# A change to a kernel

A Trainium2 kernel in raw Bass. Each change is traced through the code before it is run; then its result is given, and at the end why.

## The inputs

From the reference program:

~~~python
kernel_name = 'mk_prb_d1_jaxref_r4_9bbe10'
~~~

The reference program's inputs, by name, type and shape:

~~~text
L0_attn_x: float32 [2, 2048, 512]
L0_attn_Wq: float32 [512, 512]
L0_attn_bq: float32 [512]
L0_attn_Wk: float32 [512, 64]
L0_attn_bk: float32 [64]
L0_attn_Wv: float32 [512, 64]
L0_attn_bv: float32 [64]
L0_attn_Wo: float32 [512, 512]
L0_attn_bo: float32 [512]
L0_ffn_gate_w: float32 [512, 8]
L0_ffn_w_gate: float32 [8, 512, 352]
L0_ffn_w_up: float32 [8, 512, 352]
L0_ffn_w_down: float32 [8, 352, 512]
L0_ffn_sw_gate: float32 [512, 704]
L0_ffn_sw_up: float32 [512, 704]
L0_ffn_sw_down: float32 [704, 512]
~~~

## The kernel

This version passes the check below. Parts that the changes do not touch are left out, as marked.

~~~python
from contextlib import ExitStack
import concourse.bass as bass
from concourse import mybir
from concourse.alu_op_type import AluOpType as ALU
ACT = mybir.ActivationFunctionType
AX = mybir.AxisListType
F32 = mybir.dt.float32
F32R = mybir.dt.float32r
BF16 = mybir.dt.bfloat16
I32 = mybir.dt.int32
P = 128
MASKED = -3.0e38
EPS = 1e-5
def layer_kernel(nc, x, Wq, bq, Wk, bk, Wv, bv, Wo, bo, gate_w, w_gate, w_up, w_down,
                 sw_gate, sw_up, sw_down, out):
    B, T, D = x.shape
    E, _, H = w_gate.shape
    HS = sw_gate.shape[1]
    KV = Wk.shape[1]
    DH = 32
    NKV = KV // DH
    TILES = B * T // P
    DK = D // P
    HC = -(-H // P)
# ... lines 25 to 27 left out
    SLOT_TILES = 2 * B * T // P + E
    HG = P // DH
    GROUPS = D // P
    QB = 512
    NQB = T // QB
    KT = T // P
    SCALE = float(DH) ** -0.5
    KROWS = 3 * DH
    QROWS = KROWS + 2
# ... lines 37 to 46 left out
    slot_d = dram("slot_token_scratch", (SLOT_TILES * P, 1), I32)
# ... lines 48 to 55 left out
    def wait(eng, sem, value):
        if not isinstance(value, int) or value > 0:
            eng.wait_ge(sem, value)
    def wait_apart(eng, sem, value, passed):
        if not isinstance(value, int) or value > 0:
            eng.wait_ge(sem, value)
            eng.sem_inc(passed, 1)
    outer = ExitStack()
    with outer:
        def keep(name, shape, dt=F32):
            return outer.enter_context(nc.sbuf_tensor(name, shape, dt))
        ident = keep("ident", [P, P])
        ident16 = keep("ident16", [P, P], BF16)
        below16 = keep("masked_above_diagonal", [P, P], BF16)
        above16 = keep("masked_below_diagonal", [P, P], BF16)
# ... lines 71 to 76 stand in the diff
            def sb(name, shape, dt=F32):
                return ctx.enter_context(nc.sbuf_tensor(name, shape, dt))
            def pb(name, shape, dt=F32):
                return ctx.enter_context(nc.psum_tensor(name, shape, dt))
            def sem(name):
                return ctx.enter_context(nc.semaphore(name))
            raw_in = sb("raw_in", [P, DK, C_END])
            raw_gu = sb("raw_gu", [P, DK, 2 * HS])
            raw_dn = sb("raw_dn", [P, SC, D])
            in_h, in_l = sb("in_h", [P, DK, C_END], F32R), sb("in_l", [P, DK, C_END], F32R)
            gu_h, gu_l = sb("gu_h", [P, DK, 2 * HS], F32R), sb("gu_l", [P, DK, 2 * HS], F32R)
# ... lines 88 to 95 left out
            seed = sb("seed", [P, 1], I32)
            newton = sb("newton", [P, 3, 3])
            xn = sb("xn", [P, D])
            xT_h, xT_l = sb("xT_h", [P, DK, P], F32R), sb("xT_l", [P, DK, P], F32R)
            q_sb = sb("q_sb", [P, D])
# ... lines 101 to 109 stand in the diff
            p_x = pb("p_x", [P, DK, P])
            p_q = pb("p_q", [P, D])
# ... lines 112 to 114 left out
            p_g, p_u = p_gu[:, 0:2, 0:HS // 2], p_gu[:, 2:4, 0:HS // 2]
# ... lines 116 to 121 left out
            x_loaded, xr_loaded, xr_ready = sem("x_loaded"), sem("xr_loaded"), sem("xr_ready")
            ln_step, xn_done = sem("ln_step"), sem("xn_done")
# ... lines 124 to 137 stand in the diff
                    body(t)
                body(TILES - 2)
# ... lines 140 to 209 left out
            def _(act):
                act.wait_ge(w_loaded[0], 64)
                act.activation(in_h[:], raw_in[:], ACT.Copy).then_inc(w_hi, 1)
                def xT_hi(t):
                    act.wait_ge(xT_done, t + 1)
                    wait(act, qkv_done, t)
                    wait(act, gu_done, t)
                    act.activation(xT_h[:], p_x[:], ACT.Copy).then_inc(xTh_done, 1)
                xT_hi(0)
                act.wait_ge(w_loaded[1], 32)
                act.activation(gu_h[:], raw_gu[:], ACT.Copy).then_inc(w_hi, 1)
                act.wait_ge(w_loaded[2], 32)
                act.activation(dn_h[:, 0:SC - 1, :], raw_dn[:, 0:SC - 1, :], ACT.Copy).then_inc(w_hi, 1)
                act.activation(dn_h[0:S_REST, SC - 1, :], raw_dn[0:S_REST, SC - 1, :], ACT.Copy).then_inc(w_hi, 1)
                def body(t):
                    before, here, after = has(t)
                    if before:
                        act.wait_ge(hT_done, t)
                        act.activation(hT_h[:], p_hT[:, 0:SC, :], ACT.Copy).then_inc(hTh_done, 1)
# ... lines 229 to 236 stand in the diff
                    if after:
                        xT_hi(t + 1)
                steps(act, body)
            @block.vector
            def _(dve):
                def normalise(t):
                    base = LN_STEPS * t
                    n = 0
                    def done(ins):
                        nonlocal n
                        n += 1
                        ins.then_inc(ln_step, 1)
                        dve.wait_ge(ln_step, base + n)
                    dve.wait_ge(x_loaded, 16 * (t + 1))
                    done(dve.bn_stats(stats[:], xs[:]))
                    dve.sem_inc(passed, 1)
                    done(dve.bn_aggr(mean_var[:], stats[:]))
                    done(dve.tensor_scalar_add(ve[:], mean_var[:, 1:2], EPS))
                    done(dve.tensor_scalar(seed[:], ve[:].bitcast(I32), 1, None, ALU.logical_shift_right))
                    done(dve.tensor_scalar(seed[:], seed[:], -1.0, float(0x5F3759DF), ALU.mult, ALU.add))
                    y = seed[:].bitcast(F32)
                    for i in range(3):
                        done(dve.scalar_tensor_tensor(out=newton[:, i, 0:1], in0=y, scalar=y, in1=ve[:],
                                                      op0=ALU.mult, op1=ALU.mult))
                        done(dve.tensor_scalar(newton[:, i, 1:2], newton[:, i, 0:1], -0.5, 1.5, ALU.mult, ALU.add))
                        done(dve.tensor_tensor(newton[:, i, 2:3], newton[:, i, 1:2], y, ALU.mult))
                        y = newton[:, i, 2:3]
                    assert n == LN_STEPS
                    wait(dve, xT_done, t)
                    wait(dve, xn_stored, 16 * t)
                    dve.tensor_scalar(xn[:], xs[:], mean_var[:, 0:1], y, ALU.subtract, ALU.mult).then_inc(xn_done, 1)
# ... lines 268 to 283 left out
                def body(t):
# ... lines 285 to 288 left out
                    if here:
                        dve.wait_ge(qkv_done, t + 1)
                        wait(dve, kT_done, t)
                        dve.tensor_tensor(k_raw[:], p_kv[:, 0:KV].rearrange("p (g d) -> p g d", g=NKV),
                                          bias[:, C_KV:C_KV + KV].rearrange("p (g d) -> p g d", g=NKV),
                                          ALU.add).then_inc(k_split, 1)
                        dve.tensor_tensor(v_all[:, bass.ds(t, 1), :], p_kv[:, KV:2 * KV].unsqueeze(1),
                                          bias[:, C_KV + KV:C_GATE].unsqueeze(1), ALU.add)
                        dve.tensor_copy(logits[:, bass.ds(t, 1), :], p_kv[:, 2 * KV:2 * KV + E].unsqueeze(1))
                        dve.wait_ge(k_split, 4 * t + 1)
                        dve.tensor_copy(k_aug[:, :, 0:DH], k_raw[:]).then_inc(k_split, 1)
                        dve.tensor_copy(k_aug[:, :, DH:2 * DH], k_raw[:]).then_inc(k_split, 1)
                        dve.wait_ge(k_split, 4 * t + 3)
                        dve.tensor_tensor(k_aug[:, :, 2 * DH:3 * DH], k_raw[:], k_aug[:, :, 0:DH],
                                          ALU.subtract).then_inc(k_split, 1)
                        wait(dve, q_stored, 16 * t)
                        dve.tensor_tensor(q_sb[:], p_q[:], bias[:, 0:D], ALU.add).then_inc(qkv_out, 1)
                    if after:
# ... lines 307 to 323 stand in the diff
                        if not (isinstance(t, int) and t < 2):
                            dve.wait_ge(y_stored, 16 * (t - 1))
                        dve.tensor_tensor(y_sb[:], p_dn[:], xr[:], ALU.add).then_inc(y_done, 1)
                steps(dve, body)
            @block.tensor
            def _(pe):
                def product(dst, lhs, rhs, chunks, k_rows=None):
                    n, last = 0, 3 * chunks - 1
                    for c in range(chunks):
                        rows = P if k_rows is None or c < chunks - 1 else k_rows
                        for a, b in ((0, 0), (0, 1), (1, 0)):
                            ins = pe.matmul(dst, lhs[a][0:rows, c, :], rhs[b](c, rows), start=(n == 0),
                                            stop=(n == last))
                            n += 1
                    return ins
                def transpose_x(t):
                    pe.wait_ge(xn_done, t + 1)
                    wait(pe, xTl_done, t)
                    for c in range(DK):
                        ins = pe.transpose(p_x[:, c, :], xn[:, c * P:(c + 1) * P], ident[:])
# ... lines 344 to 348 left out
                def body(t):
# ... lines 350 to 359 left out
                    if before:
                        pe.wait_ge(h_done, t)
                        for c in range(SC):
                            ins = pe.transpose(p_hT[:, c, :], h[:, c * P:(c + 1) * P], ident[:])
                        ins.then_inc(hT_done, 1)
                    if here:
                        if isinstance(t, int) and t == 0:
                            pe.wait_ge(w_lo, 2)
                        for n in range(4):
                            if n == 2:
                                wait(pe, hTl_done, t)
                            ins = product(p_gu[:, n, 0:HS // 2], (xT_h, xT_l),
# ... lines 372 to 374 left out
                        for g in range(NKV):
                            ins = pe.transpose(p_kT[:, g, :], k_aug[:, g, :].bitcast(F32), ident[:])
# ... lines 377 to 387 left out
        with ExitStack() as ctx:
            def sb(name, shape, dt=F32):
                return ctx.enter_context(nc.sbuf_tensor(name, shape, dt))
            def sem(name):
                return ctx.enter_context(nc.semaphore(name))
            rank = sb("rank", [P, E])
            earlier = sb("earlier", [P, P])
# ... lines 395 to 401 stand in the diff
            chosen = sb("chosen", [P, 2, TILES, E])
            both = sb("both", [P, TILES, E])
# ... lines 404 to 407 left out
            cnt = sb("cnt", [P, 4, E])
            cnt_i = sb("cnt_i", [P, 2, E], I32)
# ... lines 410 to 421 stand in the diff
            @block.gpsimd
            def _(pool):
# ... lines 424 to 427 left out
                pool.iota(token[:], [[P, TILES]], base=0, channel_multiplier=1).then_inc(made, 1)
                pool.memset(ones[:], 1.0).then_inc(made, 1)
                pool.memset(zeros[:], 0.0).then_inc(made, 1)
                pool.memset(zero_slots[:], 0).then_inc(made, 1)
                pool.wait_ge(made, 6)
                pool.affine_select(out=earlier[:], in_=ones[:], pattern=[[1, P]], compare_op=ALU.is_gt, fill=0.0,
# ... lines 434 to 445 stand in the diff
                act.activation(score[:], tmp[:], ACT.Exp).then_inc(exp_done, 1)
            @block.tensor
            def _(pe):
# ... lines 449 to 451 left out
                pe.matmul(p_whole[:], ones[:], both[:], start=True, stop=True).then_inc(counted, 1)
            @block.vector
            def _(dve):
                n = 0
                def done(ins):
                    nonlocal n
                    n += 1
                    ins.then_inc(step, 1)
                    dve.wait_ge(step, n)
# ... lines 461 to 483 left out
                done(dve.tensor_tensor(within[:], within[:], p_within[:], ALU.add))
# ... lines 485 to 487 left out
                done(dve.tensor_scalar(cnt[:, 0, :], cnt_i[:, 1, :], float(P), None, ALU.mult))
                done(dve.tensor_tensor_scan(cnt[:, 1, :], cnt[:, 0, :], zeros[:, 0:E], 0.0, ALU.add, ALU.add))
                done(dve.tensor_tensor(cnt[:, 2, :], cnt[:, 1, :], cnt[:, 0, :], ALU.subtract))
                done(dve.tensor_tensor(within[:], within[:],
                                       cnt[:, 2, :].unsqueeze(1).to_broadcast([P, TILES, E]), ALU.add))
                for c in range(2):
                    done(dve.tensor_tensor(tmp[:], chosen[:, c], within[:], ALU.mult))
                    done(dve.tensor_reduce(slot_f[:, c, :], tmp[:], AX.X, ALU.add))
                done(dve.tensor_copy(slot_of[:], slot_f[:]))
# ... lines 497 to 503 stand in the diff
                                                  in1=owner[:, e - 1, :], op0=ALU.is_ge, op1=ALU.add))
                done(dve.tensor_copy(expert_of[:], owner[:, E - 2, :]))
        with ExitStack() as ctx:
            def sb(name, shape, dt=F32):
                return ctx.enter_context(nc.sbuf_tensor(name, shape, dt))
            def sem(name):
                return ctx.enter_context(nc.semaphore(name))
            UNITS = B * GROUPS
            k_next = sb("k_next", [QROWS, T], F32R)
            k_cur = sb("k_cur", [QROWS, T], F32R)
            v_cur = sb("v_cur", [P, KT, DH])
            ones = sb("ones_v", [P, DH])
            q_raw = sb("q_raw", [P, 2, 4, P])
            q_aug = sb("q_aug", [P, 2, 4, HG, QROWS], F32R)
            q_stack = sb("q_stack", [QROWS, 2, HG, T], F32R)
# ... lines 519 to 525 stand in the diff
            p_o = ctx.enter_context(nc.psum_tensor("p_o", [P, QB], F32))
            p_sum = ctx.enter_context(nc.psum_tensor("p_sum", [P, QB], F32))
            rows_set, k_loaded, kv_cur = sem("rows_set"), sem("k_loaded"), sem("kv_cur")
            q_loaded = [sem("q_loaded0"), sem("q_loaded1")]
            split_step, q_split = sem("split_step"), sem("q_split")
# ... lines 531 to 537 stand in the diff
                            for qb in range(NQB)]
                first = [[("t1", qb, h_) for h_ in range(HG)] for qb in range(NQB)]
                last = [[("t2", qb, h_) for h_ in range(HG)] for qb in range(NQB)]
                return [first[qb] + by_block[qb] + [("fin", qb)] + last[qb] for qb in range(NQB)]
            PREP = [a for blk in preparation() for a in blk]
            NUMBER = {}
# ... lines 544 to 547 left out
            STEPS = [(qb, kt) for qb in range(NQB) for kt in range(4 * (qb + 1))]
            NS = len(STEPS)
# ... lines 550 to 581 left out
            def _(sp):
                sp.wait_ge(rows_set, 2)
                sp.dma_start(k_next[0:KROWS, :].bitcast(F32), k_d[:, 0, :]).then_inc(k_loaded, 16)
                def load_q(u, qb):
                    slot = qb % 2
                    wait(sp, q_split, 4 * u + qb - 1)
                    src = q_d.rearrange("t p d -> p t d")[:, bass.ds(u // GROUPS * KT + 4 * qb, 4),
                                                          bass.ds(u % GROUPS * P, P)]
                    sp.dma_start(q_raw[:, slot], src).then_inc(q_loaded[slot], 16)
                def store_o(u, qb):
                    sp.wait_ge(o_ready, 4 * u + qb + 1)
                    dst = at_d[bass.ds(u, 1), :, qb * QB:(qb + 1) * QB].rearrange("a p q -> (a p) q")
                    sp.dma_start(dst, o_sb[:, qb % 2]).then_inc(o_stored[qb % 2], 16)
                for qb in range(NQB):
                    load_q(0, qb)
                def pair(i, work):
                    for half in range(2):
                        u = 2 * i + half
                        if half == 0 and not (isinstance(i, int) and i == UNITS // 2 - 1):
                            sp.wait_ge(kv_cur, 2 * (i + 1))
                            if isinstance(i, int):
                                sp.wait_ge(prep_read, len([a for a in ahead if a[0] != "fin"]))
                            sp.dma_start(k_next[0:KROWS, :].bitcast(F32), k_d[:, bass.ds(i + 1, 1), :].rearrange(
                                "r a t -> r (a t)")).then_inc(k_loaded, 16)
                        more = work[half] is not beside_none
                        for qb in range(NQB):
                            if more and qb < NQB:
                                load_q(u + 1, qb)
                            store_o(u, qb)
                units(sp, pair)
                for s in o_stored:
# ... lines 613 to 635 stand in the diff
                    act.activation(k_cur[0:KROWS, :], k_next[0:KROWS, :].bitcast(F32), ACT.Copy).then_inc(kv_cur, 1)
                    for half in range(2):
                        u = 2 * i + half
                        for s, (qb, kt) in enumerate(STEPS):
                            q0 = q_first(qb, kt)
                            for pr in range(2):
                                act.wait_ge(sc_done, 2 * (NS * u + s) + pr + 1)
                                wait(act, pv_done, NS * u + s - 1)
# ... lines 644 to 649 stand in the diff
                FIN_STEPS = 2
                def atom(u, a):
                    qb = a[1]
                    if a[0] == "fin":
                        base = FIN_STEPS * (4 * u + qb)
                        dve.wait_ge(prep_read, ATOMS * u + NUMBER[("s", qb, HG - 1, 3, qb)] + 1)
                        n = 4 * HG * (qb + 1)
                        dve.tensor_reduce(row_max[:, qb % 2], chunk_max[:, qb % 2, 0:n].rearrange(
                            "p (r c) -> p r c", c=qb + 1), AX.X, ALU.max).then_inc(fin_step, 1)
                        dve.wait_ge(fin_step, base + 1)
                        rows = row_max[:, qb % 2].rearrange("p (h t) -> p t h", h=HG).unsqueeze(3)
                        hi = q_aug[:, qb % 2, :, :, KROWS:KROWS + 1]
                        dve.tensor_scalar(hi, rows, -1.0, None, ALU.mult).then_inc(fin_step, 1)
                        dve.wait_ge(fin_step, base + 2)
                        dve.scalar_tensor_tensor(out=q_aug[:, qb % 2, :, :, KROWS + 1:QROWS], in0=rows, scalar=-1.0,
                                                 in1=hi, op0=ALU.mult, op1=ALU.subtract).then_inc(max_done, 1)
                        return
                    n = NUMBER[a]
                    dve.wait_ge(prep_made, ATOMS * u + n + 1)
                    bank = p_prep[:, n % 2]
                    if a[0] == "s":
                        _, qb, h_, qt, c = a
                        at = (h_ * 4 + qt) * (qb + 1) + c
                        keys = 512 if c < qb else (qt + 1) * P
                        dve.tensor_reduce(chunk_max[:, qb % 2, at:at + 1], bank[:, 0:keys], AX.X,
                                          ALU.max).then_inc(prep_read, 1)
                    else:
                        _, qb, h_ = a
                        r0, r1 = (0, KROWS) if a[0] == "t1" else (KROWS, QROWS)
                        dve.tensor_copy(q_stack[r0:r1, par(u), h_, qb * QB:(qb + 1) * QB],
                                        bank[r0:r1, :]).then_inc(prep_read, 1)
                parity = {"of": 0}
                def par(u):
                    return parity["of"]
                def beside_step(u, half, atoms):
# ... lines 685 to 697 stand in the diff
                for a in ahead:
                    parity["of"] = 0
                    atom(0, a)
                def pair(i, work):
                    wait(dve, pv_done, NS * 2 * i)
                    dve.tensor_copy(v_cur[:], v_all[:, bass.ds(2 * i // GROUPS * KT, KT),
                                                    bass.ds(i % NKV * DH, DH)]).then_inc(kv_cur, 1)
# ... lines 705 to 713 stand in the diff
                def atom(u, half, ahead_by, a):
                    if a[0] == "fin":
                        return
                    n, qb, slot, par = NUMBER[a], a[1], a[1] % 2, (half + ahead_by) % 2
                    u = u + ahead_by
                    wait(pe, prep_read, ATOMS * u + n - 1)
                    bank = p_prep[:, n % 2]
                    if a[0] == "s":
                        _, qb, h_, qt, c = a
                        pe.wait_ge(prep_read, ATOMS * u + NUMBER[("t1", qb, h_)] + 1)
                        keys = keys_of(half, ahead_by) if keys_from is None else keys_from
                        q0 = qb * QB + qt * P
                        lhs = q_stack[0:KROWS, par, h_, q0:q0 + P]
                        if c < qb:
                            ins = pe.matmul(bank[:, 0:512], lhs, keys[0:KROWS, c * 512:(c + 1) * 512], start=True,
                                            stop=True)
                        else:
                            pe.matmul(bank[:, 0:(qt + 1) * P], lhs, keys[0:KROWS, c * 512:c * 512 + (qt + 1) * P],
                                      start=True, stop=False)
                            ins = pe.matmul(bank[:, qt * P:(qt + 1) * P], ident16[:], below16[:], start=False,
                                            stop=True)
                    else:
                        _, qb, h_ = a
                        if a[0] == "t1":
                            pe.wait_ge(q_split, 4 * u + qb + 1)
                            rows = KROWS
                        else:
                            pe.wait_ge(max_done, 4 * u + qb + 1)
                            rows = QROWS
                        for qt in range(4):
                            ins = pe.transpose(bank[0:rows, qt * P:(qt + 1) * P],
                                               q_aug[:, slot, qt, h_, 0:rows].bitcast(F32), ident[:])
                        if a[0] == "t2" and h_ == HG - 1:
                            ins.then_inc(prep_made, 1)
                            pe.wait_ge(prep_made, ATOMS * u + n + 1)
# ... lines 749 to 782 stand in the diff
                for a in ahead:
                    atom(0, 0, 0, a)
                keys_from = None
                def pair(i, work):
# ... lines 787 to 802 stand in the diff
                return ctx.enter_context(nc.sbuf_tensor(name, shape, dt))
            def pb(name, shape):
                return ctx.enter_context(nc.psum_tensor(name, shape, F32))
            def sem(name):
                return ctx.enter_context(nc.semaphore(name))
            w_gu = sb("w_gu", [P, E, DK, 2, H])
            w_dn = sb("w_dn", [P, E, HC, D])
            slot_token = sb("slot_token", [P, SLOT_TILES], I32)
# ... lines 811 to 819 stand in the diff
            p_x = pb("p_xr", [P, DK, P])
            p_g, p_u = pb("p_gr", [P, 512]), pb("p_ur", [P, 512])
            p_hT = pb("p_hTr", [P, HC, P])
            p_y = pb("p_yr", [P, D])
            w_loaded, slots_loaded, padded = sem("w_loaded_r"), sem("slots_loaded"), sem("padded")
# ... lines 825 to 834 stand in the diff
                body(1, 1)
                with eng.Fori(1, SLOT_TILES // 2 - 1) as i:
# ... lines 837 to 877 left out
            def _(act):
                def body(t, k):
                    before, here, after = has(t)
                    if here and isinstance(t, int) and t == 0:
                        act.wait_ge(xT_done, 1)
                        act.activation(xT[:], p_x[:], ACT.Copy).then_inc(xT_out, 1)
                    if before:
                        act.wait_ge(hT_done, t)
                        act.activation(hT[:], p_hT[:], ACT.Copy).then_inc(hT_out, 1)
# ... lines 887 to 893 stand in the diff
                    if before:
                        act.wait_ge(y_out, t)
# ... lines 896 to 899 left out
            def _(dve):
                dve.wait_ge(padded, 1)
# ... lines 902 to 916 stand in the diff
                            dve.wait_ge(y_stored, 16 * (t - 1))
# ... lines 918 to 920 left out
            def _(pe):
                def transpose_x(t, k):
                    pe.wait_ge(gathered[k], 16 * (t // 2 + 1))
                    wait(pe, xT_out, t)
                    for c in range(DK):
                        ins = pe.transpose(p_x[:, c, :], xg[:, k, c * P:(c + 1) * P], ident[:])
                    ins.then_inc(xT_done, 1)
                def expert(t):
                    pe.sem_inc(passed_pe, 1)
                    return pe.value_load(expert_of[0:1, bass.ds(t, 1)], min_val=0, max_val=E - 1)
                transpose_x(0, 0)
                def body(t, k):
                    before, here, after = has(t)
                    if before:
                        pe.wait_ge(h_done, t)
                        for c in range(HC):
                            ins = pe.transpose(p_hT[:, c, :], h[:, c * P:(c + 1) * P], ident[:])
                        ins.then_inc(hT_done, 1)
                    if here:
# ... lines 940 to 942 left out
                        for n, dst in enumerate((p_g, p_u)):
                            for c in range(DK):
                                w = w_gu[:, bass.ds(e, 1), c, n, :].rearrange("p a n -> p (a n)")
                                ins = pe.matmul(dst[:, 0:H], xT[:, c, :], w, start=(c == 0), stop=(c == DK - 1))
# ... lines 947 to 949 left out
                    if before:
# ... lines 951 to 954 left out
                        for c in range(HC):
                            r = P if c < HC - 1 else H_REST
                            w = w_dn[0:r, bass.ds(e, 1), c, :].rearrange("p a n -> p (a n)")
                            ins = pe.matmul(p_y[:], hT[0:r, c, :], w, start=(c == 0), stop=(c == HC - 1))
                        ins.then_inc(y_done, 1)
                both_slots(pe, body, SLOT_TILES)
        with ExitStack() as ctx:
            def sb(name, shape, dt=F32):
                return ctx.enter_context(nc.sbuf_tensor(name, shape, dt))
            def sem(name):
                return ctx.enter_context(nc.semaphore(name))
# ... lines 966 to 1067 left out
~~~

## The check

Each version is built for the chip and then run in the instruction-level simulator with its race detector on. The run must end, and the outputs must be finite and agree with the reference within bounds. A version can fail by a data race, a semaphore race, a deadlock, NaN or inf, wrong values, a read of memory that it has not written, or a refusal by the build. The simulator fills memory that was never written with NaN and refuses most reads of bytes that still belong to an earlier tile.

## Change 1, to the kernel above

~~~diff
--- before.py
+++ after.py
@@ -71,6 +71,8 @@
         logits = keep("logits", [P, TILES, E])
         v_all = keep("v_all", [P, TILES, KV])
         slot_of = keep("slot_of", [P, 2, TILES], I32)
+        token = keep("token", [P, TILES], I32)
+        row_i = keep("row_i", [P, 2, 2, TILES], I32)
         weight_of = keep("weight_of", [P, 2, TILES])
         expert_of = keep("expert_of", [P, SLOT_TILES], I32)
         with ExitStack() as ctx:
@@ -101,9 +103,7 @@
             k_raw = sb("k_raw", [P, NKV, DH])
             k_aug = sb("k_aug", [P, NKV, KROWS], F32R)
             k_sb = sb("k_sb", [KROWS, NKV, P], F32R)
-            eg = sb("eg", [P, HS])
-            sig = sb("sig", [P, HS])
-            gs = sb("gs", [P, HS])
+            act_g = sb("act_g", [P, HS])
             h = sb("h", [P, SC * P])
             hT_h, hT_l = sb("hT_h", [P, SC, P], F32R), sb("hT_l", [P, SC, P], F32R)
             y_sb = sb("y_sb", [P, D])
@@ -124,14 +124,13 @@
             xT_done, xTh_done, xTl_done = sem("xT_done"), sem("xTh_done"), sem("xTl_done")
             qkv_done, qkv_out, k_split = sem("qkv_done"), sem("qkv_out"), sem("k_split")
             kT_done, kT_out = sem("kT_done"), sem("kT_out")
-            gu_done, eg_done, h_step, h_done = sem("gu_done"), sem("eg_done"), sem("h_step"), sem("h_done")
+            gu_done, silu_done, h_done = sem("gu_done"), sem("silu_done"), sem("h_done")
             hT_done, hTh_done, hTl_done = sem("hT_done"), sem("hTh_done"), sem("hTl_done")
             dn_done, y_done = sem("dn_done"), sem("y_done")
             passed = sem("passed")
             xn_stored, q_stored, k_stored, y_stored = (sem("xn_stored"), sem("q_stored"), sem("k_stored"),
                                                        sem("y_stored"))
             LN_STEPS = 14
-            H_STEPS = 3
             def steps(eng, body):
                 body(0)
                 with eng.Fori(1, TILES - 2) as t:
@@ -229,8 +228,8 @@
                     if here:
                         act.wait_ge(gu_done, t + 1)
                         wait(act, h_done, t)
-                        act.activation(eg[:].rearrange("p (a n) -> p a n", a=2), p_g, ACT.Exp,
-                                       scale=-1.0).then_inc(eg_done, 1)
+                        act.activation(act_g[:].rearrange("p (a n) -> p a n", a=2), p_g,
+                                       ACT.Silu).then_inc(silu_done, 1)
                         act.wait_ge(kT_done, t + 1)
                         wait(act, k_stored, 16 * t)
                         act.activation(k_sb[:], p_kT, ACT.Copy).then_inc(kT_out, 1)
@@ -307,17 +306,10 @@
                         normalise(t + 1)
                         xT_lo(t + 1)
                     if here:
-                        def done(ins, n):
-                            ins.then_inc(h_step, 1)
-                            dve.wait_ge(h_step, H_STEPS * t + n)
-                        dve.wait_ge(eg_done, t + 1)
-                        done(dve.tensor_scalar_add(sig[:], eg[:], 1.0), 1)
-                        done(dve.reciprocal(sig[:], sig[:]), 2)
-                        done(dve.tensor_tensor(gs[:].rearrange("p (a n) -> p a n", a=2), p_g,
-                                               sig[:].rearrange("p (a n) -> p a n", a=2), ALU.mult), 3)
+                        dve.wait_ge(silu_done, t + 1)
                         wait(dve, hT_done, t)
                         dve.tensor_tensor(h[:, 0:HS].rearrange("p (a n) -> p a n", a=2), p_u,
-                                          gs[:].rearrange("p (a n) -> p a n", a=2), ALU.mult).then_inc(h_done, 1)
+                                          act_g[:].rearrange("p (a n) -> p a n", a=2), ALU.mult).then_inc(h_done, 1)
                     if before:
                         dve.wait_ge(dn_done, t)
                         dve.wait_ge(xr_ready, t)
@@ -395,7 +387,6 @@
             ones = sb("ones", [P, P])
             zeros = sb("zeros", [P, TILES])
             tile_start = sb("tile_start", [P, SLOT_TILES])
-            token = sb("token", [P, TILES], I32)
             score = sb("score", [P, TILES, E])
             tmp = sb("tmp", [P, TILES, E])
             left = sb("left", [P, TILES, E])
@@ -410,12 +401,11 @@
             owner = sb("owner", [P, E, SLOT_TILES])
             slot_f = sb("slot_f", [P, 2, TILES])
             zero_slots = sb("zero_slots", [P, SLOT_TILES], I32)
-            row_i = sb("row_i", [P, 2, 2, TILES], I32)
             p_within = ctx.enter_context(nc.psum_tensor("p_within", [P, TILES, E], F32))
             p_whole = ctx.enter_context(nc.psum_tensor("p_whole", [P, TILES, E], F32))
             made, step, exp_done, counted = sem("made"), sem("step"), sem("exp_done"), sem("counted")
             score_ready, both_ready = sem("score_ready"), sem("both_ready")
-            slots_ready, cleared, scattered = sem("slots_ready"), sem("cleared"), sem("scattered")
+            cleared = sem("cleared")
             def over_e(ap):
                 return ap.unsqueeze(2).to_broadcast([P, TILES, E])
             block = ctx.enter_context(nc.Block())
@@ -434,12 +424,6 @@
                                    base=0, channel_multiplier=-1).then_inc(made, 1)
                 pool.dma_start(slot_d.rearrange("(p t) o -> p (t o)", p=P), zero_slots[:]).then_inc(cleared, 16)
                 pool.wait_ge(cleared, 16)
-                pool.wait_ge(slots_ready, 1)
-                for c in range(2):
-                    for t in range(TILES):
-                        pool.indirect_dma_start(slot_d, bass.IndirectOffsetOnAxis(row_i[:, 1, c, t:t + 1], 0),
-                                                token[:, t:t + 1], None).then_inc(scattered, 16)
-                pool.wait_ge(scattered, 16 * 2 * TILES)
             @block.scalar
             def _(act):
                 act.wait_ge(score_ready, 1)
@@ -497,7 +481,7 @@
                 done(dve.tensor_scalar(row_i[:, 0], slot_of[:], P.bit_length() - 1, None, ALU.logical_shift_right))
                 done(dve.tensor_scalar(slot_f[:], slot_f[:], float(SLOT_TILES), None, ALU.mult))
                 dve.scalar_tensor_tensor(out=row_i[:, 1], in0=row_i[:, 0], scalar=float(1 - P * SLOT_TILES),
-                                         in1=slot_f[:], op0=ALU.mult, op1=ALU.add).then_inc(slots_ready, 1)
+                                         in1=slot_f[:], op0=ALU.mult, op1=ALU.add)
                 done(dve.tensor_scalar(owner[:, 0, :], tile_start[:], cnt[:, 1, 0:1], None, ALU.is_ge))
                 for e in range(1, E - 1):
                     done(dve.scalar_tensor_tensor(out=owner[:, e, :], in0=tile_start[:], scalar=cnt[:, 1, e:e + 1],
@@ -519,7 +503,9 @@
             chunk_max = sb("chunk_max", [P, 2, 4 * HG * NQB])
             row_max = sb("row_max", [P, 2, 4 * HG])
             probs = sb("probs", [P, 2, HG, QB])
-            inv_sum = sb("inv_sum", [P, QB])
+            o_raw = sb("o_raw", [P, 2, QB])
+            sum_raw = sb("sum_raw", [P, 2, QB])
+            inv_sum = sb("inv_sum", [P, 2, QB])
             o_sb = sb("o_sb", [P, 2, QB])
             p_prep = ctx.enter_context(nc.psum_tensor("p_prep", [P, 2, 512], F32))
             p_sc = ctx.enter_context(nc.psum_tensor("p_sc", [P, HG, QB], F32))
@@ -531,7 +517,8 @@
             prep_made, prep_read = sem("prep_made"), sem("prep_read")
             fin_step, max_done, aug_read = sem("fin_step"), sem("max_done"), sem("aug_read")
             sc_done, exp_done, pv_done = sem("sc_done"), sem("exp_done2"), sem("pv_done")
-            norm_step, o_ready, passed = sem("norm_step"), sem("o_ready"), sem("passed_a")
+            o_out, inv_done, o_ready = sem("o_out"), sem("inv_done"), sem("o_ready")
+            scattered, passed = sem("scattered"), sem("passed_a")
             o_stored = [sem("o_stored0"), sem("o_stored1")]
             def preparation():
                 by_block = [[("s", qb, h_, qt, c) for h_ in range(HG) for qt in range(4) for c in range(qb + 1)]
@@ -613,23 +600,45 @@
                     sp.wait_ge(s, 16 * 2 * UNITS)
             @block.gpsimd
             def _(pool):
-                def split(u):
+                def split(u, qb):
+                    slot = qb % 2
+                    pool.wait_ge(q_loaded[slot], 16 * (2 * u + qb // 2 + 1))
+                    wait(pool, aug_read, 4 * u + qb - 1)
+                    pool.sem_inc(passed, 1)
+                    raw = q_raw[:, slot].rearrange("p t (h d) -> p t h d", h=HG)
+                    pool.tensor_copy(q_aug[:, slot, :, :, 0:DH], raw).then_inc(split_step, 1)
+                    pool.tensor_copy(q_aug[:, slot, :, :, 2 * DH:3 * DH], raw).then_inc(split_step, 1)
+                    pool.wait_ge(split_step, 2 * (4 * u + qb + 1))
+                    pool.tensor_tensor(q_aug[:, slot, :, :, DH:2 * DH], raw, q_aug[:, slot, :, :, 0:DH],
+                                       ALU.subtract).then_inc(q_split, 1)
+                def weigh_out(u, qb):
+                    n, slot = 4 * u + qb, qb % 2
+                    pool.wait_ge(inv_done, 4 * (n + 1))
+                    wait(pool, o_stored[slot], 16 * (2 * u + qb // 2))
+                    pool.tensor_tensor(o_sb[:, slot], o_raw[:, slot], inv_sum[:, slot], ALU.mult).then_inc(o_ready, 1)
+                for qb in range(NQB):
+                    split(0, qb)
+                for c in range(2):
+                    for t in range(TILES):
+                        pool.indirect_dma_start(slot_d, bass.IndirectOffsetOnAxis(row_i[:, 1, c, t:t + 1], 0),
+                                                token[:, t:t + 1], None).then_inc(scattered, 16)
+                pool.wait_ge(scattered, 16 * 2 * TILES)
+                with pool.Fori(1, UNITS) as u:
+                    split(u, 0)
                     for qb in range(NQB):
-                        slot = qb % 2
-                        pool.wait_ge(q_loaded[slot], 16 * (2 * u + qb // 2 + 1))
-                        wait(pool, aug_read, 4 * u + qb - 1)
-                        pool.sem_inc(passed, 1)
-                        raw = q_raw[:, slot].rearrange("p t (h d) -> p t h d", h=HG)
-                        pool.tensor_copy(q_aug[:, slot, :, :, 0:DH], raw).then_inc(split_step, 1)
-                        pool.tensor_copy(q_aug[:, slot, :, :, 2 * DH:3 * DH], raw).then_inc(split_step, 1)
-                        pool.wait_ge(split_step, 2 * (4 * u + qb + 1))
-                        pool.tensor_tensor(q_aug[:, slot, :, :, DH:2 * DH], raw, q_aug[:, slot, :, :, 0:DH],
-                                           ALU.subtract).then_inc(q_split, 1)
-                split(0)
-                with pool.Fori(1, UNITS) as u:
-                    split(u)
+                        if qb + 1 < NQB:
+                            split(u, qb + 1)
+                        weigh_out(u - 1, qb)
+                for qb in range(NQB):
+                    weigh_out(UNITS - 1, qb)
             @block.scalar
             def _(act):
+                def take_out(u, qb):
+                    slot = qb % 2
+                    act.wait_ge(pv_done, NS * u + starts[qb + 1])
+                    wait(act, o_ready, 4 * u + qb - 1)
+                    act.activation(o_raw[:, slot], p_o[:], ACT.Copy).then_inc(o_out, 1)
+                    act.activation(sum_raw[:, slot], p_sum[:], ACT.Copy).then_inc(o_out, 1)
                 def pair(i, work):
                     act.wait_ge(k_loaded, 16 * (i + 1))
                     wait(act, pv_done, NS * 2 * i)
@@ -644,6 +653,9 @@
                                 act.activation(probs[:, s % 2, 2 * pr:2 * pr + 2, q0:QB],
                                                p_sc[:, 2 * pr:2 * pr + 2, q0:QB], ACT.Exp,
                                                scale=SCALE).then_inc(exp_done, 1)
+                            if s in starts[1:]:
+                                take_out(u, qb - 1)
+                        take_out(u, NQB - 1)
                 units(act, pair)
             @block.vector
             def _(dve):
@@ -685,13 +697,13 @@
                     for ahead_by, a in atoms:
                         parity["of"] = (half + ahead_by) % 2
                         atom(u + ahead_by, a)
-                def normalise(u, qb):
-                    n = 4 * u + qb
-                    dve.wait_ge(pv_done, NS * u + starts[qb + 1])
-                    dve.reciprocal(inv_sum[:], p_sum[:]).then_inc(norm_step, 1)
-                    dve.wait_ge(norm_step, n + 1)
-                    wait(dve, o_stored[qb % 2], 16 * (2 * u + qb // 2))
-                    dve.tensor_tensor(o_sb[:, qb % 2], p_o[:], inv_sum[:], ALU.mult).then_inc(o_ready, 1)
+                def invert(u, qb, piece):
+                    n, slot, w = 4 * u + qb, qb % 2, QB // 4
+                    if piece == 0:
+                        dve.wait_ge(o_out, 2 * (n + 1))
+                        wait(dve, o_ready, n - 1)
+                    dve.reciprocal(inv_sum[:, slot, piece * w:(piece + 1) * w],
+                                   sum_raw[:, slot, piece * w:(piece + 1) * w]).then_inc(inv_done, 1)
                 dve.memset(k_next[KROWS:QROWS, :].bitcast(F32), 1.0).then_inc(rows_set, 1)
                 dve.memset(k_cur[KROWS:QROWS, :].bitcast(F32), 1.0).then_inc(rows_set, 1)
                 dve.memset(ones[:], 1.0).then_inc(rows_set, 1)
@@ -705,9 +717,16 @@
                     for half in range(2):
                         u = 2 * i + half
                         for s, (qb, kt) in enumerate(STEPS):
-                            beside_step(u, half, work[half][s])
-                            if s + 1 == starts[qb + 1]:
-                                normalise(u, qb)
+                            atoms = work[half][s]
+                            if s in starts[1:]:
+                                cut = [len(atoms) * j // 4 for j in range(5)]
+                                for j in range(4):
+                                    invert(u, qb - 1, j)
+                                    beside_step(u, half, atoms[cut[j]:cut[j + 1]])
+                            else:
+                                beside_step(u, half, atoms)
+                        for j in range(4):
+                            invert(u, NQB - 1, j)
                 units(dve, pair)
             @block.tensor
             def _(pe):
@@ -749,34 +768,33 @@
                             pe.sem_inc(aug_read, 1)
                             return
                     ins.then_inc(prep_made, 1)
-                def scores(u, half, s):
+                def scores(u, half, s, h_):
                     qb, kt = STEPS[s]
                     q0 = q_first(qb, kt)
-                    if kt == 0:
+                    if kt == 0 and h_ == 0:
                         pe.wait_ge(prep_read, ATOMS * u + NUMBER[("t2", qb, HG - 1)] + 1)
-                    for pr in range(2):
-                        wait(pe, exp_done, 2 * (NS * u + s) + pr - 1)
-                        for h_ in (2 * pr, 2 * pr + 1):
-                            diagonal = kt >= 4 * qb
-                            ins = pe.matmul(p_sc[:, h_, q0:QB], k_cur[:, kt * P:(kt + 1) * P],
-                                            q_stack[:, half, h_, qb * QB + q0:(qb + 1) * QB], start=True,
-                                            stop=not diagonal)
-                            if diagonal:
-                                ins = pe.matmul(p_sc[:, h_, q0:q0 + P], ident16[:], above16[:], start=False,
-                                                stop=True)
+                    if h_ % 2 == 0:
+                        wait(pe, exp_done, 2 * (NS * u + s) + h_ // 2 - 1)
+                    diagonal = kt >= 4 * qb
+                    ins = pe.matmul(p_sc[:, h_, q0:QB], k_cur[:, kt * P:(kt + 1) * P],
+                                    q_stack[:, half, h_, qb * QB + q0:(qb + 1) * QB], start=True,
+                                    stop=not diagonal)
+                    if diagonal:
+                        ins = pe.matmul(p_sc[:, h_, q0:q0 + P], ident16[:], above16[:], start=False, stop=True)
+                    if h_ % 2 == 1:
                         ins.then_inc(sc_done, 1)
-                def weigh(u, s):
+                def weigh(u, s, dst, lhs):
                     qb, kt = STEPS[s]
                     q0 = q_first(qb, kt)
-                    pe.wait_ge(exp_done, 2 * (NS * u + s) + 2)
-                    if kt == 0:
-                        wait(pe, o_ready, 4 * u + qb)
-                    first, last = kt == 0, s + 1 == starts[qb + 1]
-                    for dst, lhs in ((p_o, v_cur[:, kt, :]), (p_sum, ones[:])):
-                        for h_ in range(HG):
-                            ins = pe.matmul(dst[h_ * DH:(h_ + 1) * DH, q0:QB], lhs, probs[:, s % 2, h_, q0:QB],
-                                            start=first, stop=last)
-                    ins.then_inc(pv_done, 1)
+                    if dst is p_o:
+                        pe.wait_ge(exp_done, 2 * (NS * u + s) + 2)
+                        if kt == 0:
+                            wait(pe, o_out, 2 * (4 * u + qb))
+                    for h_ in range(HG):
+                        ins = pe.matmul(dst[h_ * DH:(h_ + 1) * DH, q0:QB], lhs, probs[:, s % 2, h_, q0:QB],
+                                        start=(kt == 0), stop=(s + 1 == starts[qb + 1]))
+                    if dst is p_sum:
+                        ins.then_inc(pv_done, 1)
                 keys_from = k_next
                 pe.wait_ge(rows_set, 3)
                 pe.wait_ge(k_loaded, 16)
@@ -787,16 +805,26 @@
                     pe.wait_ge(kv_cur, 2 * (i + 1))
                     for half in range(2):
                         u = 2 * i + half
-                        scores(u, half, 0)
+                        for h_ in range(HG):
+                            scores(u, half, 0, h_)
                         if half == 1 and work[1] is not beside_none:
                             pe.wait_ge(k_loaded, 16 * (i + 2))
                         for s in range(NS):
                             mine = work[half][s]
-                            for ahead_by, a in mine:
-                                atom(u, half, ahead_by, a)
-                            if s + 1 < NS:
-                                scores(u, half, s + 1)
-                            weigh(u, s)
+                            late = s + 1 < NS and STEPS[s + 1][1] == 0
+                            first = HG if s + 1 == NS else 0
+                            gaps = 1 if late else HG + 2 - first
+                            for j in range(first, HG + 2):
+                                if j - first < gaps:
+                                    lo, hi = (len(mine) * (j - first + n) // gaps for n in (0, 1))
+                                    for ahead_by, a in mine[lo:hi]:
+                                        atom(u, half, ahead_by, a)
+                                if j < HG:
+                                    scores(u, half, s + 1, j)
+                                elif j == HG:
+                                    weigh(u, s, p_o, v_cur[:, STEPS[s][1], :])
+                                else:
+                                    weigh(u, s, p_sum, ones[:])
                 units(pe, pair)
         with ExitStack() as ctx:
             def sb(name, shape, dt=F32):
@@ -811,9 +839,7 @@
             index = sb("index", [P, 2], I32)
             xg = sb("xg", [P, 2, D])
             xT = sb("xT", [P, DK, P])
-            eg = sb("eg_r", [P, H])
-            sig = sb("sig_r", [P, H])
-            gs = sb("gs_r", [P, H])
+            act_g = sb("act_gr", [P, H])
             h = sb("h_r", [P, HC * P])
             hT = sb("hT", [P, HC, P])
             ye = sb("ye", [P, D])
@@ -825,10 +851,9 @@
             passed, passed_pe = sem("passed_r"), sem("passed_pe")
             index_set, gathered = sem("index_set"), [sem("gathered0"), sem("gathered1")]
             xT_done, xT_out = sem("xT_done_r"), sem("xT_out_r")
-            gu_done, eg_done, h_step, h_done = sem("gu_done_r"), sem("eg_done_r"), sem("h_step_r"), sem("h_done_r")
+            gu_done, silu_done, h_done = sem("gu_done_r"), sem("silu_done_r"), sem("h_done_r")
             hT_done, hT_out, y_done, y_out, y_stored = (sem("hT_done_r"), sem("hT_out_r"), sem("y_done_r"),
                                                         sem("y_out_r"), sem("y_stored_r"))
-            H_STEPS = 3
             W_DMAS = 4
             def both_slots(eng, body, upto):
                 body(0, 0)
@@ -887,7 +912,7 @@
                     if here:
                         act.wait_ge(gu_done, t + 1)
                         wait(act, h_done, t)
-                        act.activation(eg[:], p_g[:, 0:H], ACT.Exp, scale=-1.0).then_inc(eg_done, 1)
+                        act.activation(act_g[:], p_g[:, 0:H], ACT.Silu).then_inc(silu_done, 1)
                     if after:
                         act.wait_ge(xT_done, t + 2)
                         act.activation(xT[:], p_x[:], ACT.Copy).then_inc(xT_out, 1)
@@ -902,15 +927,9 @@
                 def body(t, k):
                     before, here, after = has(t)
                     if here:
-                        def done(ins, n):
-                            ins.then_inc(h_step, 1)
-                            dve.wait_ge(h_step, H_STEPS * t + n)
-                        dve.wait_ge(eg_done, t + 1)
-                        done(dve.tensor_scalar_add(sig[:], eg[:], 1.0), 1)
-                        done(dve.reciprocal(sig[:], sig[:]), 2)
-                        done(dve.tensor_tensor(gs[:], p_g[:, 0:H], sig[:], ALU.mult), 3)
+                        dve.wait_ge(silu_done, t + 1)
                         wait(dve, hT_done, t)
-                        dve.tensor_tensor(h[:, 0:H], p_u[:, 0:H], gs[:], ALU.mult).then_inc(h_done, 1)
+                        dve.tensor_tensor(h[:, 0:H], p_u[:, 0:H], act_g[:], ALU.mult).then_inc(h_done, 1)
                     if before:
                         dve.wait_ge(y_done, t)
                         if not (isinstance(t, int) and t < 2):
~~~

### Trace

**Step 1. The hunks, in order.**
- Outer scope: `token` and `row_i` become `keep` tensors.
- Shared-expert stage: `eg`, `sig`, `gs` become `act_g`; `eg_done`, `h_step` become `silu_done`; ACT issues `ACT.Silu` from `p_g`; the DVE chain shrinks to one multiply of `p_u`.
- Routing stage: local `token`, `row_i`, `slots_ready`, `scattered` go; the indirect scatter leaves its Pool block; the `row_i[:, 1]` write loses its increment.
- Attention buffers: `o_raw`, `sum_raw` added, `inv_sum` gets two slots; `norm_step` becomes `o_out`, `inv_done`; `scattered` is added.
- Attention Pool: `split(u, qb)`, the scatter, and new `weigh_out`, which increments `o_ready`.
- Attention ACT: `take_out` copies `p_o` and `p_sum` to SBUF.
- Attention DVE: `normalise` becomes four-piece `invert`.
- Attention PE: `scores` per head, `weigh` per destination, atoms spread into gaps; the wait at kt 0 is on `o_out`.
- Routed stage: the same Silu change.

**Step 2. Silu, shared expert.** Is `act_g` safe against reuse? ACT runs `wait(act, h_done, t)` before writing it. At t=0 there is no wait; at t=1 it needs one `h_done`, fired by the DVE multiply that read `act_g` for tile 0. DVE waits `silu_done, t + 1`: 1 at the first trip. `p_g` is read by ACT after `gu_done, t + 1`, and PE's `pe.wait_ge(h_done, t)` precedes the next products; `h_done` follows `silu_done`, so the ACT read is over. DVE's inputs are one PSUM tensor (`p_u`) and one SBUF tensor, which respects the limit of one PSUM tensor input. The scalar engine page of the Trainium skill lists Silu among the activation functions. Closed.

**Step 3. Silu, routed expert.** The same pattern on `p_g[:, 0:H]` and `p_u[:, 0:H]`, with `act.wait_ge(gu_done, t + 1)` and `wait(act, h_done, t)`. The blocks removed took their own waits (`eg_done`, `h_step`) with them, and no printed line still waits on those. Closed.

**Step 4. The scatter's operands.** Who writes `token` and `row_i` before the scatter? `pool.iota(token[:], ...)` increments `made`, and `pool.wait_ge(made, 6)` follows. `row_i[:, 1]` is written by DVE without an increment, yet later DVE instructions go through `done`, which waits on `step`; VectorE's queue is strict FIFO, so the final `done` on `expert_of` is behind it. The reader is in the next `nc.Block()`. What the block boundary emits is not printed; `slot_of` and `expert_of` cross it in the same manner, so no fault is established here. `slot_d` was zeroed and awaited by `pool.wait_ge(cleared, 16)`, and Pool waits for the full `16 * 2 * TILES` of `scattered`.

**Step 5. PSUM evacuation, PE against ACT.** Block number n = 4u + qb. Each `take_out` gives two `o_out`. PE at kt 0 of block n waits `2 * (4 * u + qb)`, which is every take-out of blocks 0 to n-1. With blocks of 4, 8, 12 and 16 steps, `starts` is 0, 4, 12, 24, 40. ACT at s=4 does its exps, then `take_out(0, 0)`, waiting `pv_done` 4. PE issues scores(4) in trip s=3, before `weigh(3)`, so `pv_done` 4 does not need exp 4's consumer. `weigh(4)` then waits `o_out` 2. No cycle between these two. `pv_done` rises on the `p_sum` matmul, which follows `p_o` in order.

**Step 6. Slots of `o_raw`, `sum_raw`, `inv_sum`.** `take_out` for n waits `o_ready` n-1, so block n-2, the slot's last user, is multiplied out. `invert` piece 0 waits `o_out` 2(n+1) and `o_ready` n-1. `weigh_out` waits `inv_done` 4(n+1), all four pieces. Its operands are SBUF only, legal for GpSimd. The counts hold.

**Step 7. PE's gaps.** For an ordinary s, gaps is 6 and the atoms are cut over j=0..5. For s+1 opening a block, gaps is 1, so all atoms precede the score that waits on `NUMBER[("t2", qb, HG - 1)]`. For s = NS-1, first is 4 and gaps is 2. Every atom is issued once, in order.

**Step 8. Pool's new order against SP.** `o_ready` now comes only from Pool, whose stream mixes `split` and `weigh_out`. After the u=0 splits and the scatter, the first `Fori` trip (u=1) runs: `split(1, 0)`; in qb=0, `split(1, 1)` and then `weigh_out(0, 0)`; in qb=1, `split(1, 2)` and then `weigh_out(0, 1)`; and so on. Can `split(1, 1)` go ahead before any output is weighed? It needs

`pool.wait_ge(q_loaded[slot], 16 * (2 * u + qb // 2 + 1))`

with slot 1: 16 * (2 + 0 + 1) = 48. The loads on slot 1 for u=0 are qb 1 and qb 3, giving 32. The third is `load_q(1, 1)`.

SP's untouched loop for u=0 reads:

`if more and qb < NQB: load_q(u + 1, qb)` followed by `store_o(u, qb)`.

Its order is therefore `load_q(1, 0)`, `store_o(0, 0)`, `load_q(1, 1)`, `store_o(0, 1)`. `store_o(0, 0)` begins with `sp.wait_ge(o_ready, 4 * u + qb + 1)`, i.e. `o_ready` >= 1.

**Step 9. Following the cycle.** `o_ready` reaches 1 only in `weigh_out(0, 0)`. On Pool that follows `split(1, 1)`, which waits at 48. SP issues `load_q(1, 1)` only after its wait for `o_ready` 1. Pool waits on SP and SP waits on Pool. Does another source feed either semaphore? `q_loaded` is incremented only in `load_q`, and the prologue issues only u=0's four loads. `o_ready` has no other increment; the DVE one was removed with `normalise`. The old Pool stream had no output work, so `store_o(0, 0)` depended on DVE and the same SP order was harmless.

**Step 10. Could the cycle be avoided by a schedule or a left-out line?** SP's body is printed in full from `def _(sp)` to `units(sp, pair)`. If `more` were false for unit 0, `load_q(1, 1)` would never be issued and Pool would stall just the same. A wait stays at the head of its engine's stream, so timing cannot help. The upstream part is satisfiable: `split(1, 0)` needs `q_loaded[0]` 48, given by `load_q(1, 0)`, and `aug_read` 3, given by the prologue atoms of unit 0 and those beside its first steps. The stall lands exactly at `split(1, 1)`. ACT stops in turn at `take_out(0, 2)`, which waits `o_ready` 1, and then PE stops.

**Step 11. Weighing.** Steps 2 to 7 leave no fault; the block boundary in step 4 is unprinted, and the SBUF total cannot be formed from the printed lines. The cycle of steps 8 to 9 is independent of schedule and occurs in the first attention unit, before any output is stored. The forecast is that the run hangs with SP at `o_ready` 1 and Pool at `q_loaded[1]` 48.

Verdict before the run: it deadlocks (chance of passing: 3 in 100).

### Result

The version deadlocked.

~~~text
DeadlockException: Deadlock detected!
simulate(): machine quiescent with 7 timeline(s) still parked — deadlock:
  Core 0: PL waits for SP, SP waits for PL.
  The program has branches, so an instruction said to be still to come may never run.
  Core 0: PL is stuck at I-1666 (EventSemaphore, just before kernel.py:609): q_loaded1 (Sem144) is 32 and must be >= 48. SP I-1189 (DMACopy, kernel.py:577) would add 16, but comes 1 instruction after I-1187, where SP is stuck; 9 more instructions would add to it.
  Core 0: SP is stuck at I-1187 (DMACopy, kernel.py:581): o_ready (Sem157) is 0 and must be >= 1. PL I-1689 (TensorTensor, kernel.py:618) would add 1, but comes 7 instructions after I-1666, where PL is stuck; 7 more instructions would add to it.
  Core 0: ACT is stuck at I-1913 (Activation, kernel.py:640): o_ready (Sem157) is 0 and must be >= 1. PL I-1689 (TensorTensor, kernel.py:618) would add 1, but comes 7 instructions after I-1666, where PL is stuck; 7 more instructions would add to it.
  Core 0: PE is stuck at I-8649 (EventSemaphore, just before kernel.py:763): prep_read (Sem148) is 192 and must be >= 193. DVE I-4404 (TensorCopy, kernel.py:691) would add 1, but comes 2 instructions after I-4401, where DVE is stuck; 959 more instructions would add to it.
  Core 0: DVE is stuck at I-4401 (EventSemaphore, just before kernel.py:705): o_out (Sem155) is 4 and must be >= 6. ACT I-1913 (Activation, kernel.py:640) would add 1, but ACT is stuck at it; 43 more instructions would add to it.
~~~

## Trying a fix

Steps 8 and 9 found it: the message has PL at `q_loaded1` 32 of 48 and SP at `o_ready` 0 of 1. SP has to issue each load one block before the store; mending SP keeps Pool's early `split`.

~~~diff
--- before.py
+++ after.py
@@ -592,7 +592,9 @@
                                 "r a t -> r (a t)")).then_inc(k_loaded, 16)
                         more = work[half] is not beside_none
+                        if more:
+                            load_q(u + 1, 0)
                         for qb in range(NQB):
-                            if more and qb < NQB:
-                                load_q(u + 1, qb)
+                            if more and qb + 1 < NQB:
+                                load_q(u + 1, qb + 1)
                             store_o(u, qb)
                 units(sp, pair)
~~~

`load_q(1, 1)` now precedes `store_o(0, 0)` and waits only for `q_split` 4, which the prologue splits supply. Later loads wait for splits that Pool issues before the matching `weigh_out`. Load counts and slot guards stay the same. The remaining risk is `aug_read`: `split(1, 2)` and `split(1, 3)` hold back outputs, and the atom schedule is partly left out. It likely supplies them in time. A later race or wrong value could still be hidden. Chance of passing: 82 in 100.

The patched version passed the check.

The pass confirms that hoisting the loads removes the cycle and that the `aug_read` waits, guessed from the partly left-out atom schedule, are met; the patched version was not run on a chip. The patch cures the fault and keeps the change whole. With it, `store_o(0, 0)` now also stands behind the `q_split` 4 wait. Moving `weigh_out` ahead of the next `split` on Pool is another place, untried.

## Why change 1 failed

The deciding rule comes from the code: each stream stops at its wait, and here two streams need each other's later instruction. The same SP order stands in the passing kernel, where DVE's `normalise` raised `o_ready`, outside Pool's stream.

A chip would hang too (not run): the Trainium skill's page on debugging hangs lists unsatisfiable semaphore waits as a cause.

The trace in hindsight. The forecast was right, and steps 8 and 9 decided it. Step 10's ACT stop at `take_out(0, 2)` also agrees: 4 * 0 + 2 - 1 = 1. One guess: step 10 credits `aug_read` 3 to "the prologue atoms of unit 0" and those beside its first steps, while the contents of `ahead` are left out; the message shows only that Pool got past that wait. Step 5's `starts` values rest on a left-out definition, and step 4's block boundary is unprinted. The patched version's pass shows those places raise no objection in the simulator; it says nothing of the chip. No second fault showed.

To carry over. When work that signals a semaphore moves onto an engine that already waits for another stream's loads, write out both streams' orders for the first loop trip and check that neither needs an instruction behind the other's wait.
